# A change to a kernel

A Trainium2 kernel in Tile. Each change is traced through the code before it is run; then its result is given, and at the end why.

## The inputs

The reference program's inputs, by name, type and shape:

~~~text
x: float32 [32, 128, 32, 32]
L0_conv_weight: float32 [128, 128, 3, 3]
L0_conv_bias: float32 [128]
L1_conv_nin_w: float32 [128, 128]
L1_conv_bn1_g: float32 [128]
L1_conv_bn1_b: float32 [128]
L1_conv_bn1_m: float32 [128]
L1_conv_bn1_v: float32 [128]
L1_conv_in_proj_w: float32 [512, 128]
L1_conv_conv_w: float32 [256, 4]
L1_conv_conv_b: float32 [256]
L1_conv_x_proj_w: float32 [40, 256]
L1_conv_dt_proj_w: float32 [256, 8]
L1_conv_dt_proj_b: float32 [256]
L1_conv_A_log: float32 [256, 16]
L1_conv_D: float32 [256]
L1_conv_out_proj_w: float32 [128, 256]
L1_conv_nin2_w: float32 [128, 128]
L1_conv_bn2_g: float32 [128]
L1_conv_bn2_b: float32 [128]
L1_conv_bn2_m: float32 [128]
L1_conv_bn2_v: float32 [128]
L2_conv_conv1_w: float32 [8, 128]
L2_conv_conv1_b: float32 [8]
L2_conv_bn_g: float32 [8]
L2_conv_bn_b: float32 [8]
L2_conv_bn_m: float32 [8]
L2_conv_bn_v: float32 [8]
L2_conv_convh_w: float32 [128, 8]
L2_conv_convh_b: float32 [128]
L2_conv_convw_w: float32 [128, 8]
L2_conv_convw_b: float32 [128]
L2_conv_mlpx_w1: float32 [128, 128]
L2_conv_mlpx_b1: float32 [128]
L2_conv_mlpx_w2: float32 [128, 128]
L2_conv_mlpx_b2: float32 [128]
L2_conv_mlpy_w1: float32 [128, 128]
L2_conv_mlpy_b1: float32 [128]
L2_conv_mlpy_w2: float32 [128, 128]
L2_conv_mlpy_b2: float32 [128]
L2_conv_adjust_w: float32 [128, 256]
L2_conv_mx_in_w: float32 [512, 128]
L2_conv_mx_conv_w: float32 [256, 1, 4]
L2_conv_mx_conv_b: float32 [256]
L2_conv_mx_xproj_w: float32 [40, 256]
L2_conv_mx_dt_w: float32 [256, 8]
L2_conv_mx_dt_b: float32 [256]
L2_conv_mx_Alog: float32 [256, 16]
L2_conv_mx_D: float32 [256]
L2_conv_mx_out_w: float32 [128, 256]
L2_conv_my_in_w: float32 [512, 128]
L2_conv_my_conv_w: float32 [256, 1, 4]
L2_conv_my_conv_b: float32 [256]
L2_conv_my_xproj_w: float32 [40, 256]
L2_conv_my_dt_w: float32 [256, 8]
L2_conv_my_dt_b: float32 [256]
L2_conv_my_Alog: float32 [256, 16]
L2_conv_my_D: float32 [256]
L2_conv_my_out_w: float32 [128, 256]
L3_conv_pre_w: float32 [4, 128]
L3_conv_pre_b: float32 [4]
L3_conv_q_weights: float32 [2, 4, 3]
L3_conv_post_w: float32 [128, 4]
L3_conv_post_b: float32 [128]
~~~

## The kernel

This version passes the check below. Parts that the changes do not touch are left out, as marked.

~~~python
import math
from contextlib import ExitStack
import ml_dtypes
import numpy as np
import concourse.bacc as bacc
import concourse.bass as bass
import concourse.tile as tile
from concourse import mybir
from concourse.bass_utils import run_bass_kernel_spmd
F32 = mybir.dt.float32
BF16 = mybir.dt.bfloat16
AF = mybir.ActivationFunctionType
ALU = mybir.AluOpType
AX = mybir.AxisListType
PSUM = bass.MemoryType.PSUM
P = 128
S = 32
HW = S * S
L = S + 3
DS = 16
DTR = 8
NQ = 4
MAGIC = 12582912.0
TWO_PI = float(np.nextafter(np.float32(2.0 * math.pi), np.float32(0.0)))
VEC = [
# ... lines 26 to 32 left out
VI = {n: i for i, n in enumerate(VEC)}
V8 = ["L2_conv_conv1_b", "L2_conv_bn_g", "L2_conv_bn_b", "L2_conv_bn_m", "L2_conv_bn_v"]
def constants():
# ... lines 36 to 41 left out
    for t in range(16):
# ... lines 43 to 45 left out
        for k in range(16):
            d = sum(s * ((k >> (3 - w)) & 1) for w, s in enumerate(signs)) % 4
            start[t, k] = ((0, 1, 0, -1) if t < 8 else (1, 0, -1, 0))[d] / 8.0
    ez = np.array([[1 - 2 * ((k >> (3 - w)) & 1) for k in range(16)] * 2 for w in range(NQ)])
    small = np.zeros((16, 16 + 1 + 16 + 32))
# ... lines 51 to 55 left out
def halves(a):
    return np.stack([a[:P], a[P:]], axis=1)
def spread_projection(w):
    out = np.zeros((P, w.shape[1]), w.dtype)
    out[:DS] = w[DTR + DS :]
    out[32 : 32 + DS] = w[DTR : DTR + DS]
    for j in range(4):
        out[32 * j + DS : 32 * j + DS + DTR] = w[:DTR]
    return out
def spread_rate(w, b):
    out = np.zeros((P, 2 * P), w.dtype)
    for j in range(4):
        out[32 * j + DS : 32 * j + DS + DTR] = w.T
        out[32 * j + DS + DTR] = b
    return out
def ones_row():
    out = np.zeros((P, 1), np.float32)
    out[DS + DTR :: 32] = 1.0
    return out
def selectors():
    s = np.zeros((3, DS, DS, P), np.float32)
    for n in range(DS):
        s[:, n, n] = 1.0
    return s.reshape(3 * DS, DS, P).astype(ml_dtypes.bfloat16)
def mamba_arrays(in_w, conv_w, conv_b, xp_w, dt_w, dt_b, a_log, d, out_w, flips):
    ins = [in_w[:, ::-1] if f else in_w for f in flips]
    outs = [out_w[::-1] if f else out_w for f in flips]
    return {
        "uw": np.stack([w[: 2 * P].T for w in ins], axis=1),
        "zw": np.stack([w[2 * P :].T for w in ins], axis=1),
        "cw": conv_w.reshape(2 * P, 4).T.reshape(1, 4, 2 * P),
        "pv": halves(np.concatenate([conv_b[:, None], dt_b[:, None], d[:, None], a_log], axis=1)),
        "xw": halves(spread_projection(xp_w).T),
        "dw": spread_rate(dt_w, dt_b),
        "ow": np.stack([halves(w.T) for w in outs], axis=1),
    }
def layout(i):
    big, small = constants()
    g = lambda n: np.asarray(i[n])
    n = g("x").shape[0]
    out = {
# ... lines 97 to 118 left out
    for name, args, flips in (
        ("m1", [g("L1_conv_" + k) for k in keys1], (False, True)),
        ("mx", [g("L2_conv_mx_" + k) for k in keys2], (False,)),
        ("my", [g("L2_conv_my_" + k) for k in keys2], (False,)),
    ):
        for k, v in mamba_arrays(*args, flips).items():
            out[f"{name}_{k}"] = v
    return {k: np.ascontiguousarray(v) for k, v in out.items()}
def back(ap):
    step, count = ap.ap[-1]
    return bass.AP(ap.tensor, ap.offset + step * (count - 1), [*ap.ap[:-1], (-step, count)])
class Work:
    BUFS = {
        "uc": 4, "dt": 3, "du": 3, "dut": 2, "parts": 2, "dbl": 2, "cc": 3, "da": 5, "hh": 4,
        "bt": 2, "but": 3,
    }
    def __init__(self, pool):
        self.pool = pool
    def tile(self, shape, dtype, tag, name):
        return self.pool.tile(shape, dtype, tag=tag, name=name, bufs=self.BUFS.get(tag, 1))
class Mamba:
    def __init__(self, k, pool, name, variants):
        nc, d = k.nc, k.d
        self.zw = pool.tile([P, variants, 2 * P], F32, name=f"{name}_zw")
        self.xw = pool.tile([P, 2, P], F32, name=f"{name}_xw")
        self.dw = pool.tile([P, 2 * P], F32, name=f"{name}_dw")
        self.ow = pool.tile([P, variants, 2, P], F32, name=f"{name}_ow")
        self.pv = pool.tile([P, 2, 3 + DS], F32, name=f"{name}_pv")
        self.wc = pool.tile([P, variants, 4, 2 * P], F32, name=f"{name}_wc")
        self.na = pool.tile([P, 2, DS], F32, name=f"{name}_na")
        self.skip = pool.tile([P, 2, P], F32, name=f"{name}_skip")
        for key in ("zw", "xw", "dw", "ow", "pv"):
            nc.scalar.dma_start(getattr(self, key), d[f"{name}_{key}"])
        uw = k.work.tile([P, variants, 2 * P], F32, name=f"{name}_uw", tag="sz")
        nc.sync.dma_start(uw, d[f"{name}_uw"])
        for t in range(4):
            cw = k.work.tile([P, 2 * P], F32, name=f"{name}_cw{t}", tag="cc")
            nc.sync.dma_start(cw, d[f"{name}_cw"][:, t].to_broadcast([P, 2 * P]))
            for v in range(variants):
                nc.vector.tensor_tensor(self.wc[:, v, t], uw[:, v], cw, ALU.mult)
        nc.scalar.activation(self.na, self.pv[:, :, 3:], AF.Exp)
        nc.vector.tensor_scalar(self.na, self.na, -1.0, None, ALU.mult)
        for h in range(2):
            nc.vector.tensor_scalar(self.skip[:, h], k.ident, self.vec(2, h), None, ALU.mult)
    def vec(self, which, h):
        return self.pv[:, h, which : which + 1]
class Stage:
    def __init__(
        self, run, *, pe=0.0, act=0.0, pool=0.0, dve=0.0, takes=False, gap=1, at=0, when=lambda: True
    ):
        self.run, self.cost = run, (pe, act, pool, dve)
        self.takes, self.gap, self.at, self.when = takes, gap, at, when
class Direction:
    def __init__(self, k, m, v, taps, here, view, T, *, reverse=False, first=True, last=True, segment=None,
                 turned=False):
        self.turned = turned
        self.k, self.m, self.v, self.T = k, m, v, T
        self.taps, self.here, self.view = taps, here, view
        self.reverse, self.first, self.last, self.segment = reverse, first, last, segment
        self.uc, self.dt, self.du, self.dut = [None] * 2, [None] * 2, [None] * 2, [None] * 2
        self.ch = min(512, T)
        self.chunks = [slice(c, c + self.ch) for c in range(0, T, self.ch)]
        self.bl = min(P, T)
        self.nb = T // self.bl
        self.per = min(4, self.nb)
    def stages(self, at=0):
        k, m, v, T, ch = self.k, self.m, self.v, self.T, self.ch
        nc = k.nc
        n = len(self.chunks)
        blocks = [(h, c) for h in range(2) for c in range(n)]
        def new(tag):
            return k.work.tile([P, T], F32, tag=tag, name=tag)
        def project(h, c, part):
            def run():
                if (c, part) == (0, 0):
                    self.uc[h] = new("uc")
                if part == 0:
                    self.ps = k.mm(ch)
                    k.open += 1
                ps = self.ps
                for j in (2 * part, 2 * part + 1):
                    nc.tensor.matmul(
                        self.view(ps), m.wc[:, v, j, h * P : (h + 1) * P], self.taps(j, c),
                        start=(j == 0), stop=(j == 3),
                    )
                if part == 1:
                    k.open -= 1
                    k.later(
                        lambda: k.silu(self.uc[h][:, self.chunks[c]], ps, bias=m.vec(0, h)),
                        more=c + 1 < n,
                    )
            return run
        def small(c):
            def run():
                cs = self.chunks[c]
                ps = k.mm(ch)
                if c == 0:
                    self.dbl = new("dbl")
                for h in range(2):
                    nc.tensor.matmul(ps, m.xw[:, h], self.uc[h][:, cs], start=(h == 0), stop=(h == 1))
                k.later(
                    lambda: nc.scalar.activation(self.dbl[:, cs], ps, AF.Identity, bias=k.ones)
                )
            return run
        def keep():
            self.rows = k.dram.tile([DS, T], F32, tag="rows", name="rows")
            nc.sync.dma_start(self.rows, self.dbl[:DS])
        def turn():
# ... lines 227 to 233 left out
            self.bt = k.work.tile([P, self.nb, 32], F32, tag="bt", name="bt")
            k.later(
                lambda: nc.scalar.copy(
                    self.bt[: self.bl].rearrange("p b n -> p (b n)"), ps[: self.bl, : 32 * self.nb]
                )
            )
        def split():
            b = self.bt[: self.bl, :, :DS]
            self.three = k.work.tile([P, self.nb, 3, DS], BF16, tag="three", name="three")
            rest = k.work.tile([P, self.nb, DS], F32, tag="rest", name="rest")[: self.bl]
            three = self.three[: self.bl]
            nc.gpsimd.tensor_copy(three[:, :, 0], b)
            nc.gpsimd.tensor_tensor(rest, b, three[:, :, 0], ALU.subtract)
            nc.gpsimd.tensor_copy(three[:, :, 1], rest)
            nc.gpsimd.tensor_tensor(rest, rest, three[:, :, 1], ALU.subtract)
            nc.gpsimd.tensor_copy(three[:, :, 2], rest)
        def unturn():
            ps = k.psm.tile([P, T], BF16, tag="mm", name="mm")
            for b in range(self.nb):
                nc.tensor.matmul(
                    ps[: 3 * DS, b * self.bl : (b + 1) * self.bl],
                    self.three[: self.bl, b].rearrange("p j n -> p (j n)"),
                    k.half[: self.bl, : self.bl], start=True, stop=True, is_transpose=True,
                )
            self.parts = k.work.tile([3 * DS, T], BF16, tag="parts", name="parts")
            k.later(lambda: nc.scalar.copy(self.parts, ps[: 3 * DS]))
        taken = [
            Stage(project(h, c, part), pe=1.75, act=0.7 + 2.6 * part * c, takes=part == 0, at=at - 14)
            for h, c in blocks for part in range(2)
        ]
        small_ = [Stage(small(c), pe=1.75, act=0.6, takes=True, gap=1 if c else 3) for c in range(n)]
        return [
            *taken, *small_, Stage(keep, gap=2),
            Stage(turn, pe=0.9, act=0.4, takes=True), Stage(split, pool=1.8, gap=2),
            Stage(unturn, pe=0.9, act=1.0, takes=True, gap=2), *self.rates(0, at + 2),
        ]
    def rates(self, h, at=0):
# ... lines 271 to 273 left out
        def new(tag):
            return k.work.tile([P, T], F32, tag=tag, name=tag)
        def rate():
            self.dt[h], self.du[h] = new("dt"), new("du")
            t["relu"], t["w"] = new("relu"), new("w")
            k.rating = True
            for c, cs in enumerate(self.chunks):
                at = 32 * (2 * h + c)
                ps = k.mm(self.ch)
                nc.tensor.matmul(
                    ps, m.dw[at : at + 32, h * P : (h + 1) * P], self.dbl[at : at + 32, cs],
                    start=True, stop=True,
                )
                k.later(parted(cs, ps))
        def parted(cs, ps):
            def run():
                nc.scalar.activation(self.du[h][:, cs], ps, AF.Abs)
                nc.scalar.activation(t["relu"][:, cs], ps, AF.Relu)
            return run
        def expo():
            k.exps()
            nc.scalar.activation(self.du[h], self.du[h], AF.Exp, scale=-1.0)
        def rounded():
            nc.scalar.activation(t["w"], self.du[h], AF.Identity, bias=k.one)
            nc.scalar.activation(t["w"], t["w"], AF.Identity, bias=k.less)
        def log():
            k.exps()
            nc.scalar.activation(self.dt[h], self.du[h], AF.Ln, bias=k.one)
        def lost():
            nc.gpsimd.tensor_tensor(t["w"], t["w"], self.du[h], ALU.subtract)
        def whole(name, op, last=False):
            def run():
                nc.gpsimd.tensor_tensor(self.dt[h], self.dt[h], t[name], op)
                k.rating = not last
            return run
        def weighed():
            nc.gpsimd.tensor_tensor(self.du[h], self.dt[h], self.uc[h], ALU.mult)
        return [
            Stage(rate, pe=1.2, act=2.4, takes=True, at=at, when=lambda: not k.rating),
            Stage(expo, act=1.2, gap=2),
            Stage(rounded, act=2.3), Stage(log, act=1.2), Stage(lost, pool=2.4),
            Stage(whole("relu", ALU.add), pool=2.4), Stage(whole("w", ALU.subtract, True), pool=2.4),
            Stage(weighed, pool=2.4),
        ]
    def turns(self, h):
        k = self.k
        nc, B = k.nc, self.T // P
        def turn(g):
            def run():
                if g == 0:
                    self.dut[h] = k.work.tile([P, B, P], F32, tag="dut", name="dut")
                ps = k.mm()
                for b in range(4):
                    at = (4 * g + b) * P
                    nc.tensor.matmul(
                        ps[:, b * P : (b + 1) * P], self.du[h][:, at : at + P], k.ident,
                        start=True, stop=True, is_transpose=True,
                    )
                into = self.dut[h][:, 4 * g : 4 * g + 4].rearrange("p b d -> p (b d)")
                k.later(lambda: nc.scalar.copy(into, ps))
            return run
        return [Stage(turn(g), pe=0.5, act=0.6, takes=True) for g in range(B // 4)]
    def finish(self, h):
        k = self.k
        nc = k.nc
        def chunk(c, cs):
            def run():
                ps = k.mm(self.ch)
                parts = [self.back] if self.carry is None else [self.carry[:, h], self.back]
                todo = [
                    (part, b) for b in range(self.ch // self.bl) for part in parts
                ]
                for at, (part, b) in enumerate(todo):
                    nc.tensor.matmul(
                        ps[:, b * self.bl : (b + 1) * self.bl],
                        part[: self.bl, cs.start // self.bl + b], k.ident[: self.bl, : self.bl],
                        start=(at == 0), stop=(at == len(todo) - 1), is_transpose=True,
                    )
                z = self.sz[:, h, cs]
                k.later(lambda: nc.vector.tensor_tensor(z, ps, z, ALU.mult))
            return run
        return [Stage(chunk(c, cs), pe=0.9, dve=0.7, takes=True) for c, cs in enumerate(self.chunks)]
    def gates(self):
        k, m, T = self.k, self.m, self.T
        nc = k.nc
        def gate(h, c):
            def run():
                if h == 0 and c == 0:
                    self.sz = k.work.tile([P, 2, T], F32, tag="sz", name="sz")
                cs = self.chunks[c]
                ps = k.mm(self.ch)
                nc.tensor.matmul(
                    self.view(ps), m.zw[:, self.v, h * P : (h + 1) * P], self.here(c),
                    start=True, stop=True,
                )
                k.later(
                    lambda: k.silu(self.sz[:, h, cs], ps),
                    more=c + 1 < len(self.chunks),
                )
            return run
        return [
            Stage(gate(h, c), pe=0.9, act=0.6 + 2.6 * c, takes=True)
            for h in range(2) for c in range(len(self.chunks))
        ]
class Plan:
    SLOT = 3.3
    def __init__(self, k):
        self.k, self.streams = k, []
        self.credit = [0.0] * 4
    def add(self, stages, start, end):
        if stages:
            self.streams.append({"left": list(stages), "last": start - 1, "start": start, "end": end})
    def slot(self, i, steps):
        k = self.k
        self.credit = [min(c + self.SLOT - own, self.SLOT) for c, own in zip(self.credit, steps)]
        def slack(s):
            return (s["end"] - i) / sum(stage.gap for stage in s["left"])
        for s in sorted((s for s in self.streams if s["start"] <= i), key=slack):
            stage = s["left"][0]
            if i < max(stage.at, s["last"] + stage.gap):
                continue
            if stage.takes and k.open > 1 or not stage.when():
                continue
            if slack(s) > 1.2 and any(c > 0 and c_ <= 0 for c, c_ in zip(stage.cost, self.credit)):
                continue
            stage.run()
            self.credit = [c_ - c for c, c_ in zip(stage.cost, self.credit)]
            s["last"] = i
            s["left"].pop(0)
        late = [s for s in self.streams if s["left"] and s["end"] < i]
        assert not late, (i, [(s["start"], s["end"], len(s["left"])) for s in late])
        self.streams = [s for s in self.streams if s["left"]]
    def alone(self):
        k, i = self.k, 10**6
        while self.streams:
            for s in list(self.streams):
                if not k.sticky:
                    k.flush()
                s["left"].pop(0).run()
                if not s["left"]:
                    self.streams.remove(s)
            if not k.sticky:
                k.flush()
        k.flush()
class Steps:
    SLOTS = 2 * DS
    TURNED = (5, 8, 10, 13, 16, 18, 21, 24, 26, 29, 31)
    def __init__(self, k):
        self.k = k
        self.cc, self.da, self.hh, self.bu, self.but = {}, {}, {}, {}, {}
        self.sums = None
    def run(self, ways, plan):
        k = self.k
        steps = [(w, h, n) for w in ways for h in range(2) for n in range(DS)]
        self.steps = steps
        for i in range(3):
            self.load(i)
        for i in range(3):
            self.decay(i)
        self.spread(0)
        self.input(0)
        for i in range(len(steps) + 2):
            self.decay(i + 3)
            self.evict()
            if not k.sticky:
                k.flush()
            self.spread(i + 1)
            self.scan(i)
            self.input(i + 1)
            if self.has(i):
                plan.slot(i, self.load_of(i))
            self.scale(i + 4)
            self.weigh(i)
            self.add(i - 2)
            self.load(i + 3)
        self.evict()
        k.flush()
    def turned(self, i):
        return self.steps[i][0].turned and i % self.SLOTS in self.TURNED
    def load_of(self, i):
        n = (i - 2) % DS
        pe, act, pool, dve = 1.0, 1.15, 2.4, 2.3
        if n == 0:
            pe += 2.2
            act += 1.2
        if self.has(i + 1):
            pe += 1.0 if self.turned(i + 1) else 0.5
            dve += 0.0 if self.turned(i + 1) else 1.25
        if self.has(i + 4) and self.turned(i + 4):
            act += 2.5
        return pe, act, pool, dve
    def has(self, i):
        return 0 <= i < len(self.steps)
    def load(self, i):
        if not self.has(i):
            return
        k, (w, h, n) = self.k, self.steps[i]
        self.cc[i] = t = k.work.tile([P, w.T], F32, tag="cc", name="cc")
        k.nc.sync.dma_start(t, w.rows[n : n + 1].to_broadcast([P, w.T]))
    def decay(self, i):
        if not self.has(i):
            return
        k, (w, h, n) = self.k, self.steps[i]
        self.da[i] = t = k.work.tile([P, w.T], F32, tag="da", name="da")
        k.exps()
        k.nc.scalar.activation(t, w.dt[h], AF.Exp, scale=w.m.na[:, h, n : n + 1])
        if w.segment:
            k.nc.gpsimd.memset(t[:, 0 :: w.segment], 0.0)
    def spread(self, i):
        if not self.has(i):
            return
        k, (w, h, n) = self.k, self.steps[i]
        self.bu[i] = t = k.psb.tile([P, w.T], F32, tag="bu", name="bu")
        if self.turned(i):
            but = self.but.pop(i)
            for b in range(w.T // P):
                k.nc.tensor.matmul(
                    t[:, b * P : (b + 1) * P], but[:, b], k.ident,
                    start=True, stop=True, is_transpose=True,
                )
            return
        for cs in w.chunks:
            k.nc.tensor.matmul(t[:, cs], k.sel[:, n], w.parts[:, cs], start=True, stop=True)
    def scale(self, i):
        if not self.has(i) or not self.turned(i):
            return
        k, (w, h, n) = self.k, self.steps[i]
        self.but[i] = t = k.work.tile([P, w.T // P, P], F32, tag="but", name="but")
        for b in range(w.T // P):
            k.nc.scalar.activation(t[:, b], w.dut[h][:, b], AF.Copy, scale=w.bt[:, b, n : n + 1])
    def input(self, i):
        if not self.has(i) or self.turned(i):
            return
        k, (w, h, n) = self.k, self.steps[i]
        t = self.bu[i]
        k.nc.vector.tensor_tensor(t, w.du[h], t, ALU.mult)
    def scan(self, i):
        if not self.has(i):
            return
        k, (w, h, n) = self.k, self.steps[i]
        way = back if w.reverse else (lambda ap: ap)
        self.hh[i] = t = k.work.tile([P, w.T], F32, tag="hh", name="hh")
        k.nc.vector.tensor_tensor_scan(
            way(t), way(self.da.pop(i)), way(self.bu.pop(i)), 0.0, ALU.mult, ALU.add
        )
    def weigh(self, i):
        if not self.has(i):
            return
        k, (w, h, n) = self.k, self.steps[i]
        t = self.hh[i]
        k.nc.gpsimd.tensor_tensor(t, t, self.cc.pop(i), ALU.mult)
    def add(self, i):
        if not self.has(i):
            return
        k, (w, h, n) = self.k, self.steps[i]
        nc, m = k.nc, w.m
        t = self.hh.pop(i)
        blocks = [(b // w.per, b % w.per, slice(b * w.bl, (b + 1) * w.bl)) for b in range(w.nb)]
        if n == 0:
            self.y = [
                k.psy.tile([P, w.per, P], F32, tag=f"y{g}", name=f"y{g}") for g in range(w.nb // w.per)
            ]
            for g, b, at in blocks:
                nc.tensor.matmul(
                    self.y[g][: w.bl, b], w.uc[h][:, at], m.skip[:, h], start=(b == 0), stop=False
                )
        for g, b, at in blocks:
            nc.tensor.matmul(
                self.y[g][: w.bl, b], t[:, at], k.ident,
                start=False, stop=(n == DS - 1 and b == w.per - 1), is_transpose=True,
            )
        if n == DS - 1:
            self.sums = (w, h)
    def evict(self):
        if self.sums is None:
            return
        k, (w, h), self.sums = self.k, self.sums, None
        if not w.last:
            if h == 0:
                self.carry = k.work.tile([P, 2, w.nb, P], F32, tag="carry", name="carry")
            into = self.carry[:, h]
        else:
            w.back = into = k.work.tile([P, w.nb, P], F32, tag="back", name="back")
            w.carry = None if w.first else self.carry
        for g, y in enumerate(self.y):
            k.nc.scalar.copy(into[: w.bl, g * w.per : (g + 1) * w.per], y[: w.bl])
class Kernel:
    def __init__(self, tc, d, out):
        self.tc, self.nc, self.d, self.out = tc, tc.nc, d, out
        self.n = out.shape[0]
        self.waiting, self.open, self.sticky = [], 0, False
        self.plain = False
        self.rating = False
    def mm(self, cols=512):
        if len(self.waiting) + self.open > 1:
            self.flush()
        return self.psm.tile([P, cols], F32, tag="mm", name="mm")
    def silu(self, *args, **kw):
        self.nc.scalar.activation(*args, AF.Silu, **kw)
        self.plain = False
    def exps(self):
        if not self.plain:
            self.nc.scalar.preload_act_table_set("natural_log_exp_and_others")
        self.plain = True
    def later(self, read, more=False):
        self.waiting.append(read)
        self.sticky = more
    def flush(self):
        found, self.waiting, self.sticky = self.waiting, [], False
        for read in found:
            read()
    def group_stats(self, xt, pool, mv=None):
        nc = self.nc
        st = pool.tile([P, 2, 6], F32, tag="gn_st", name="gn_st")
        for j in range(2):
            nc.vector.bn_stats(st[:, j], xt[:, j * 512 : (j + 1) * 512])
        ag = pool.tile([P, 2], F32, tag="gn_ag", name="gn_ag")
        nc.vector.bn_aggr(ag, st.rearrange("p a b -> p (a b)"))
        if mv is None:
            mv = pool.tile([P, 2], F32, tag="gn_mv", name="gn_mv")
        ps = self.mm()
        nc.tensor.matmul(ps[:, 0:1], self.group, ag[:, 0:1], start=True, stop=True)
        nc.vector.tensor_copy(mv[:, 0:1], ps[:, 0:1])
        dv = pool.tile([P, 1], F32, tag="gn_dv", name="gn_dv")
        nc.vector.tensor_tensor(dv, ag[:, 0:1], mv[:, 0:1], ALU.subtract)
        nc.vector.scalar_tensor_tensor(dv, dv, dv, ag[:, 1:2], ALU.mult, ALU.add)
        ps = self.mm()
        nc.tensor.matmul(ps[:, 0:1], self.group, dv, start=True, stop=True)
        nc.scalar.activation(dv, ps[:, 0:1], AF.Sqrt, bias=self.eps)
        nc.vector.reciprocal(mv[:, 1:2], dv)
        return mv
    def normalize(self, out, xt, mv):
        self.nc.vector.tensor_scalar(out, xt, mv[:, 0:1], mv[:, 1:2], ALU.subtract, ALU.mult)
    def fold_bn(self, pool, name, g, b, m, v, rows, extra=None):
        nc = self.nc
        sc = pool.tile([rows, 1], F32, name=f"{name}_sc")
        sh = pool.tile([rows, 1], F32, name=f"{name}_sh")
        nc.scalar.activation(sc, v, AF.Sqrt, bias=self.eps[:rows])
        nc.vector.reciprocal(sc, sc)
        nc.vector.tensor_tensor(sc, sc, g, ALU.mult)
        if extra is None:
            nc.vector.tensor_tensor(sh, m, sc, ALU.mult)
            nc.vector.tensor_tensor(sh, b, sh, ALU.subtract)
        else:
            nc.vector.tensor_tensor(sh, extra, m, ALU.subtract)
            nc.vector.scalar_tensor_tensor(sh, sh, sc, b, ALU.mult, ALU.add)
        return sc, sh
    def stats_stages(self, xt, pool, mv):
        nc = self.nc
        t = {}
        def sums():
            st = pool.tile([P, 2, 6], F32, tag="gn_st", name="gn_st")
            for j in range(2):
                nc.vector.bn_stats(st[:, j], xt()[:, j * 512 : (j + 1) * 512])
            t["ag"] = pool.tile([P, 2], F32, tag="gn_ag", name="gn_ag")
            nc.vector.bn_aggr(t["ag"], st.rearrange("p a b -> p (a b)"))
        def mean():
            t["ps"] = self.mm()
            nc.tensor.matmul(t["ps"][:, 0:1], self.group, t["ag"][:, 0:1], start=True, stop=True)
            self.later(spread)
        def spread():
            nc.vector.tensor_copy(mv()[:, 0:1], t["ps"][:, 0:1])
            t["dv"] = pool.tile([P, 1], F32, tag="gn_dv", name="gn_dv")
            nc.vector.tensor_tensor(t["dv"], t["ag"][:, 0:1], t["ps"][:, 0:1], ALU.subtract)
            nc.gpsimd.tensor_tensor(t["dv"], t["dv"], t["dv"], ALU.mult)
            nc.gpsimd.tensor_tensor(t["dv"], t["dv"], t["ag"][:, 1:2], ALU.add)
        def variance():
            t["ps"] = self.mm()
            nc.tensor.matmul(t["ps"][:, 0:1], self.group, t["dv"], start=True, stop=True)
            self.later(deviation)
        def deviation():
            nc.vector.tensor_scalar(t["dv"], t["ps"][:, 0:1], 1e-5, None, ALU.add)
            nc.gpsimd.tensor_tensor(mv()[:, 1:2], t["dv"], self.power, ALU.pow)
        return [
            Stage(sums, dve=1.6), Stage(mean, pe=0.3, takes=True, gap=2),
            Stage(variance, pe=0.3, takes=True, gap=3),
        ]
    def run(self):
        tc, nc, d = self.tc, self.nc, self.d
        with ExitStack() as ctx:
            cst = ctx.enter_context(tc.tile_pool(name="cst", bufs=1))
            self.dram = ctx.enter_context(tc.tile_pool(name="dram", bufs=2, space=bass.MemoryType.DRAM))
            cbig = cst.tile([P, 2 * P], F32, name="cbig")
            nc.sync.dma_start(cbig, d["cbig"])
            self.group, self.ident = cbig[:, :P], cbig[:, P:]
            self.sel = cst.tile([3 * DS, DS, P], BF16, name="sel")
            nc.sync.dma_start(self.sel, d["sel"])
            self.half = cst.tile([P, P], BF16, name="half")
            nc.vector.tensor_copy(self.half, self.ident)
            self.ones = cst.tile([P, 1], F32, name="ones")
            nc.sync.dma_start(self.ones, d["ones"])
            self.vecs = cst.tile([P, len(VEC)], F32, name="vecs")
            nc.scalar.dma_start(self.vecs, d["vec"])
            self.eps = cst.tile([P, 1], F32, name="eps")
            nc.vector.memset(self.eps, 1e-5)
            self.one = cst.tile([P, 1], F32, name="one")
            nc.vector.memset(self.one, 1.0)
            self.less = cst.tile([P, 1], F32, name="less")
            nc.vector.memset(self.less, -1.0)
            self.power = cst.tile([P, 1], F32, name="power")
            nc.vector.memset(self.power, -0.5)
            self.stats = self.dram.tile([P, self.n, 2 * L + 2], F32, name="stats", bufs=1)
            self.x2 = self.dram.tile([self.n, P, HW], F32, name="x2", bufs=1)
            with ExitStack() as scans:
                self.work = Work(scans.enter_context(tc.tile_pool(name="work", bufs=1)))
                self.psm = scans.enter_context(tc.tile_pool(name="psm", bufs=2, space=PSUM))
                self.psb = scans.enter_context(tc.tile_pool(name="psb", bufs=2, space=PSUM))
                self.psy = scans.enter_context(tc.tile_pool(name="psy", bufs=1, space=PSUM))
                self.images()
                right = ctx.enter_context(tc.tile_pool(name="maps", bufs=1, side="right"))
                self.means = right.tile([P, self.n, 2 * L + 2], F32, name="means")
                nc.sync.dma_start(self.means, self.stats)
                self.maps = right.tile([P, self.n, 4 * S], F32, name="maps")
                self.attention(right)
            self.tail()
    def vec(self, name):
        i = VI[name]
        return self.vecs[:, i : i + 1]
    def images(self):
        tc, nc, d = self.tc, self.nc, self.d
        with ExitStack() as ctx:
            par = ctx.enter_context(tc.tile_pool(name="par", bufs=1))
            img = ctx.enter_context(tc.tile_pool(name="img", bufs=2))
            w0 = par.tile([P, 9, P], F32, name="w0")
            nc.sync.dma_start(w0, d["w0"])
            nin = par.tile([P, 2, P], F32, name="nin")
# ... lines 700 to 705 left out
            xpad = par.tile([P, S + 2, S + 2], F32, name="xpad")
            nc.gpsimd.memset(xpad, 0.0)
            hpads = []
            for j in range(2):
                hpads.append(par.tile([P, HW + 6], F32, name=f"hpad{j}"))
# ... lines 711 to 713 left out
            def layer0(im):
                hpad = im.hpad
                def load():
                    im.xt = img.tile([P, HW], F32, tag="xt", name="xt")
                    nc.sync.dma_start(
                        im.xt, d["x"][im.idx : im.idx + 1].rearrange("a p l -> p (a l)")
                    )
                    im.mv = img.tile([P, 2], F32, tag="gn_mv", name="gn_mv")
                def normalized(out, x):
                    mr = im.mv[:, 0:1]
                    nc.gpsimd.tensor_tensor(mr, mr, im.mv[:, 1:2], ALU.mult)
                    nc.gpsimd.tensor_tensor(mr, mr, self.less, ALU.mult)
                    nc.scalar.activation(out, x, AF.Identity, bias=mr, scale=im.mv[:, 1:2])
                def pad():
                    normalized(
                        xpad[:, 1 : S + 1, 1 : S + 1], im.xt.rearrange("p (h w) -> p h w", w=S)
                    )
                def conv(c, row):
                    def run():
                        if row == 0:
                            im.ps = self.mm()
                            self.open += 1
                        for jj in range(3):
                            nc.tensor.matmul(
                                im.ps.rearrange("p (h w) -> p h w", w=S), w0[:, 3 * row + jj],
                                xpad[:, 16 * c + row : 16 * c + row + 16, jj : jj + S],
                                start=(row == 0 and jj == 0), stop=(row == 2 and jj == 2),
                            )
                        if row == 2:
                            self.open -= 1
                            self.later(added(c, im.ps))
                    return run
                def added(c, ps):
                    xc = im.xt[:, c * 512 : (c + 1) * 512]
                    return lambda: nc.vector.scalar_tensor_tensor(
                        xc, ps, self.vec("L0_conv_bias"), xc, ALU.add, ALU.add
                    )
                def normal():
                    im.g2 = img.tile([P, HW], F32, tag="tmp", name="g2")
                    normalized(im.g2, im.xt)
                def inner(c):
                    def run():
                        ps = self.mm()
                        nc.tensor.matmul(
                            ps, nin[:, 0], im.g2[:, c * 512 : (c + 1) * 512], start=True, stop=True
                        )
                        self.later(
                            lambda: nc.scalar.activation(
                                hpad[:, 3 + c * 512 : 3 + (c + 1) * 512], ps, AF.Relu,
                                bias=bn[0][1], scale=bn[0][0],
                            )
                        )
                    return run
                stats = self.stats_stages(lambda: im.xt, img, lambda: im.mv)
                return [
                    Stage(load), *stats, Stage(pad, act=1.2, gap=2),
                    *(Stage(conv(c, r), pe=2.6, takes=r == 0) for c in range(2) for r in range(3)),
                    *stats, Stage(normal, act=1.2, gap=2),
                    *(Stage(inner(c), pe=0.9, act=0.8, takes=True) for c in range(2)),
                ]
            def way_out(im, w):
                def run(c):
                    def run():
                        cs = slice(c * 512, (c + 1) * 512)
                        if w.v == 0 and c == 0:
                            im.o = img.tile([P, HW], F32, tag="tmp", name="o")
                        ps = self.mm()
                        for h in range(2):
                            nc.tensor.matmul(
                                ps, m.ow[:, w.v, h], w.sz[:, h, cs], start=(h == 0), stop=(h == 1)
                            )
                        into = im.o[:, cs]
                        had = into if w.v else im.hpad[:, 3 + c * 512 : 3 + (c + 1) * 512]
                        self.later(
                            lambda: nc.vector.scalar_tensor_tensor(
                                into, ps, 0.25, had, ALU.mult, ALU.add
                            )
                        )
                    return run
                return [Stage(run(c), pe=1.75, dve=0.7, takes=True, gap=2 - c) for c in range(2)]
            def end(im):
                def inner(c):
                    def run():
                        cs = slice(c * 512, (c + 1) * 512)
                        ps = self.mm()
                        nc.tensor.matmul(ps, nin[:, 1], im.o[:, cs], start=True, stop=True)
                        self.later(
                            lambda: nc.scalar.activation(
                                im.o[:, cs], ps, AF.Relu, bias=bn[1][1], scale=bn[1][0]
                            )
                        )
                    return run
                def total():
                    nc.gpsimd.tensor_tensor(im.xt, im.xt, im.o, ALU.add)
                    nc.sync.dma_start(
                        self.x2[im.idx : im.idx + 1].rearrange("a p l -> p (a l)"), im.xt
                    )
                    im.st = img.tile([P, 2 * L + 2], F32, tag="means", name="st")
                    nc.gpsimd.memset(im.st, 0.0)
                def rows():
                    nc.vector.tensor_reduce(
                        im.st[:, 3:L], im.xt.rearrange("p (h w) -> p h w", w=S), AX.X, ALU.add
                    )
                def columns():
                    nc.vector.tensor_reduce(
                        im.st[:, L + 3 : 2 * L], im.xt.rearrange("p (h w) -> p w h", w=S),
                        AX.X, ALU.add,
                    )
                def means():
                    st, mv = im.st, im.st[:, 2 * L :]
                    both = st[:, : 2 * L].rearrange("p (a l) -> p a l", a=2)[:, :, 3:]
                    nc.vector.tensor_scalar(both, both, 1.0 / S, mv[:, 0:1], ALU.mult, ALU.subtract)
                    nc.vector.tensor_scalar(both, both, mv[:, 1:2], None, ALU.mult)
                    nc.sync.dma_start(self.stats[:, im.idx], st)
# ... lines 828 to 840 left out
                        def taps(t, c, hp=im.hpad, r=r):
                            at = (6 - t if r else t) + c * 512
                            return hp[:, at : at + 512]
                        def here(c, hp=im.hpad):
                            return hp[:, 3 + c * 512 : 3 + (c + 1) * 512]
# ... lines 846 to 879 left out
    def attention(self, right):
        tc, nc, d = self.tc, self.nc, self.d
        T = self.n * S
        ch = min(512, T)
        per = ch // S
        with ExitStack() as ctx:
            par = ctx.enter_context(tc.tile_pool(name="par2", bufs=1))
            ms = [Mamba(self, par, "mx", 1), Mamba(self, par, "my", 1)]
            c1 = par.tile([P, 8], F32, name="c1")
            nc.sync.dma_start(c1, d["c1"])
            vec8 = par.tile([8, len(V8)], F32, name="vec8")
            nc.sync.dma_start(vec8, d["vec8"])
            chw = par.tile([8, 2, P], F32, name="chw")
            nc.sync.dma_start(chw, d["chw"])
            mlp = self.work.tile([P, 4, P], F32, tag="but", name="mlp")
# ... lines 895 to 903 left out
            both8 = self.work.tile([8, 2, T], F32, tag="carry", name="g8")
            for a, m in enumerate(ms):
                def taps(t, c, a=a):
                    return self.means[:, c * per : (c + 1) * per, a * L + t : a * L + t + S]
# ... lines 908 to 918 left out
            def maps(a):
                def part(c, cs):
                    def run():
                        ps = self.mm(ch)
                        nc.tensor.matmul(ps, chw[:, a], g8s[a][:, cs], start=True, stop=True)
                        nc.scalar.activation(
                            self.maps[:, c * per : (c + 1) * per, a * S : (a + 1) * S],
                            view(ps), AF.Sigmoid, bias=biases[a],
                        )
                    return run
                return [Stage(part(c, cs), pe=0.9, act=0.7, takes=True) for c, cs in chunks]
            def out(a):
                axis = "xy"[a]
                t = {}
                def gate(c, cs):
                    if c == 0:
                        t[1] = self.work.tile([P, T], F32, tag="dbl", name="t1")
                    ps = self.mm(ch)
                    for h in range(2):
                        nc.tensor.matmul(
                            ps, ms[a].ow[:, 0, h], ways[a].sz[:, h, cs], start=(h == 0), stop=False
                        )
                    nc.tensor.matmul(ps, chw[:, a], g8s[a][:, cs], start=False, stop=True)
                    self.later(
                        lambda: nc.scalar.activation(t[1][:, cs], ps, AF.Sigmoid, bias=biases[a])
                    )
                def inner(c, cs):
                    if c == 0:
                        t[2] = self.work.tile([P, T], F32, tag="relu", name="t2")
                    ps = self.mm(ch)
                    nc.tensor.matmul(ps, mlp[:, 2 * a], t[1][:, cs], start=True, stop=True)
                    self.later(
                        lambda: nc.scalar.activation(
                            t[2][:, cs], ps, AF.Gelu, bias=self.vec(f"L2_conv_mlp{axis}_b1")
                        )
                    )
                def outer(c, cs):
                    ps = self.mm(ch)
                    nc.tensor.matmul(ps, mlp[:, 2 * a + 1], t[2][:, cs], start=True, stop=True)
                    self.later(
                        lambda: nc.scalar.activation(
                            self.maps[:, c * per : (c + 1) * per, (2 + a) * S : (3 + a) * S],
                            view(ps), AF.Identity, bias=self.vec(f"L2_conv_mlp{axis}_b2"),
                        )
                    )
# ... lines 964 to 986 left out
    def sine(self, pool, name, turns, rows, cols):
        nc = self.nc
        k = pool.tile([rows, cols], F32, name=name)
        nc.vector.tensor_scalar(k, turns, MAGIC, None, ALU.add)
        nc.vector.tensor_scalar(k, k, MAGIC, None, ALU.subtract)
        nc.vector.tensor_tensor(turns, turns, k, ALU.subtract)
        nc.scalar.activation(turns, turns, AF.Sin, scale=TWO_PI)
    def circuit(self, keep, pool):
        nc, d = self.nc, self.d
        small = keep.tile([16, 65], F32, name="csmall")
        nc.sync.dma_start(small, d["csmall"])
        signs, offset, start, ez = small[:NQ, 0:16], small[:, 16:17], small[:, 17:33], small[:NQ, 33:65]
        pre = pool.tile([NQ, P], F32, name="pre")
        nc.sync.dma_start(pre, d["pre"])
        preb = pool.tile([NQ, 1], F32, name="preb")
        nc.sync.dma_start(preb, d["preb"])
        post = pool.tile([NQ, P], F32, name="post")
        nc.sync.dma_start(post, d["post"])
        qw = pool.tile([16, 2 * NQ, 3], F32, name="qw")
        nc.sync.dma_start(qw.rearrange("p a b -> p (a b)"), d["qw"].to_broadcast([16, 24]))
        self.wt = keep.tile([P, 16], F32, name="wt")
# ... lines 1008 to 1010 left out
        self.wb = keep.tile([16, 1], F32, name="wb")
# ... lines 1012 to 1014 left out
        self.wz = keep.tile([32, P], F32, name="wz")
# ... lines 1016 to 1019 left out
        ang = pool.tile([16, 6, g], F32, name="ang")
# ... lines 1021 to 1028 left out
        u = pool.tile([16, 6, g], F32, name="u")
        for at, (x, y, neg) in enumerate(
            ((ca, ct, 1), (sa, ct, 1), (sa, ct, -1), (cb, st, 1), (cb, st, -1), (sb, st, 1))
        ):
            nc.vector.scalar_tensor_tensor(u[:, at], x, float(neg), y, ALU.mult, ALU.mult)
        nsb = pool.tile([16, g], F32, name="nsb")
# ... lines 1035 to 1040 left out
        state = pool.tile([16, 2, 16], F32, name="state_in")
        nc.vector.memset(state, 0.0)
        nc.vector.tensor_copy(state[:, 0], start)
        for layer in range(2):
            for w in range(NQ):
                gate = layer * NQ + w
                new = pool.tile([16, 2, 16], F32, name=f"state_{layer}_{w}")
# ... lines 1048 to 1066 left out
            for w in range(NQ):
                target = (w + layer % (NQ - 1) + 1) % NQ
                new = pool.tile([16, 2, 16], F32, name=f"cnot_{layer}_{w}")
                def pick(t, cbit, tbit):
                    v = t.rearrange("p r (a b c d) -> p r a b c d", a=2, b=2, c=2)
                    key = [slice(None)] * 6
                    key[2 + w], key[2 + target] = cbit, tbit
                    return v[tuple(key)]
# ... lines 1075 to 1078 left out
        self.ut = keep.tile([16, 32], F32, name="ut")
        nc.vector.tensor_copy(self.ut, state.rearrange("p r k -> p (r k)"))
    def tail(self):
        tc, nc, d = self.tc, self.nc, self.d
        with ExitStack() as ctx:
            par = ctx.enter_context(tc.tile_pool(name="par3", bufs=1))
            img = ctx.enter_context(tc.tile_pool(name="img3", bufs=3))
            self.psm = ctx.enter_context(tc.tile_pool(name="psm3", bufs=2, space=PSUM))
            psl = ctx.enter_context(tc.tile_pool(name="psl3", bufs=3, space=PSUM))
            adj = par.tile([P, 2, P], F32, name="adj")
# ... lines 1089 to 1092 left out
            for i in range(self.n):
                xt = img.tile([P, HW], F32, tag="xt", name="xt")
                nc.sync.dma_start(xt, self.x2[i])
                sah, saw, xx, xy = (self.maps[:, i, q * S : (q + 1) * S] for q in range(4))
                rh = img.tile([P, HW], F32, tag="rh", name="rh")
                rw = img.tile([P, HW], F32, tag="rw", name="rw")
                nc.vector.tensor_tensor(grid(rh), rows(sah), cols(xy), ALU.mult)
                nc.vector.tensor_tensor(grid(rw), cols(saw), rows(xx), ALU.mult)
                xn = img.tile([P, HW], F32, tag="xn", name="xn")
                self.normalize(xn, xt, self.means[:, i, 2 * L :])
                for c in range(2):
                    cs = slice(c * 512, (c + 1) * 512)
                    ps = psl.tile([P, 512], F32, tag="adj", name="adj_ps")
# ... lines 1106 to 1110 left out
                xn = img.tile([P, HW], F32, tag="xn", name="xn4")
                self.normalize(xn, xt, mv)
                kk = img.tile([16, HW], F32, tag="kk", name="kk")
                rr = img.tile([16, HW], F32, tag="rr", name="rr")
                sq = img.tile([32, HW], F32, tag="sq", name="sq")
                for c in range(2):
                    cs = slice(c * 512, (c + 1) * 512)
                    ps = psl.tile([P, 512], F32, tag="q", name="q_ps")
# ... lines 1119 to 1125 left out
                for c in range(2):
                    cs = slice(c * 512, (c + 1) * 512)
                    ps = psl.tile([P, 512], F32, tag="q", name="psi_ps")
                    nc.tensor.matmul(ps[:32], self.ut, rr[:, cs], start=True, stop=True)
                    nc.scalar.activation(sq[:, cs], ps[:32], AF.Square)
                for c in range(2):
                    cs = slice(c * 512, (c + 1) * 512)
                    ps = psl.tile([P, 512], F32, tag="q", name="out_ps")
# ... lines 1134 to 1138 left out
def build(arrays):
    nc = bacc.Bacc("TRN2", target_bir_lowering=False, num_devices=1)
    d = {
        k: nc.dram_tensor(f"in_{k}", v.shape, mybir.dt.from_np(v.dtype), kind="ExternalInput").ap()
        for k, v in arrays.items()
    }
    out = nc.dram_tensor("out", arrays["x"].shape, F32, kind="ExternalOutput").ap()
    with tile.TileContext(nc) as tc:
        Kernel(tc, d, out).run()
    return nc
def kernel(**inputs):
    arrays = layout(inputs)
    nc = build(arrays)
    r = run_bass_kernel_spmd(nc, [{f"in_{k}": v for k, v in arrays.items()}], core_ids=[0])
    n = arrays["x"].shape[0]
    return np.asarray(r.results[0]["out"]).reshape(n, P, S, S)
~~~

## The check

Each version is built for the chip and then run in the instruction-level simulator with its race detector on. The run must end, and the outputs must be finite and agree with the reference within bounds. A version can fail by a data race, a semaphore race, a deadlock, NaN or inf, wrong values, a read of memory that it has not written, or a refusal by the build. The simulator fills memory that was never written with NaN and refuses most reads of bytes that still belong to an earlier tile. Tile gives a tile its slot at its first write; tiles of one tag take their slots in the order in which the code first writes them, while other ready work may be reordered; a deadlock over slots is found when the kernel is built. The race detector takes semaphore waits and drains, with what follows from them, as order. Queue order serves between TensorE's matmuls and transposes, except in the row-tile case below; on another engine it does not order a compute instruction's write after an earlier compute instruction's read, whatever the distance. It also counts as data races, when nothing orders them, two engines on one PSUM bank and 32-partition quadrant, reads included; two matmuls from different row tiles of one tiling mode into one bank and quadrant; and two Pool instructions in which different Q7 cores both read or both write the same 16 partitions, the cores being counted from each operand's start partition. A wait on an engine's compute instruction covers its earlier compute instructions. Most reads of SBUF or PSUM bytes last written under another tensor's name are refused, padding included.

## Change 1, to the kernel above

~~~diff
--- before.py
+++ after.py
@@ -164,10 +164,11 @@
         return self.pv[:, h, which : which + 1]
 class Stage:
     def __init__(
-        self, run, *, pe=0.0, act=0.0, pool=0.0, dve=0.0, takes=False, gap=1, at=0, when=lambda: True
+        self, run, *, pe=0.0, act=0.0, pool=0.0, dve=0.0, takes=False, gap=1, at=0, when=lambda: True,
+        pair=None,
     ):
         self.run, self.cost = run, (pe, act, pool, dve)
-        self.takes, self.gap, self.at, self.when = takes, gap, at, when
+        self.takes, self.gap, self.at, self.when, self.pair = takes, gap, at, when, pair
 class Direction:
     def __init__(self, k, m, v, taps, here, view, T, *, reverse=False, first=True, last=True, segment=None,
                  turned=False):
@@ -258,7 +259,8 @@
             self.parts = k.work.tile([3 * DS, T], BF16, tag="parts", name="parts")
             k.later(lambda: nc.scalar.copy(self.parts, ps[: 3 * DS]))
         taken = [
-            Stage(project(h, c, part), pe=1.75, act=0.7 + 2.6 * part * c, takes=part == 0, at=at - 14)
+            Stage(project(h, c, part), pe=1.75, act=0.7 + 2.6 * part * c, takes=part == 0, at=at - 14,
+                  pair=(self, "uc", h))
             for h, c in blocks for part in range(2)
         ]
         small_ = [Stage(small(c), pe=1.75, act=0.6, takes=True, gap=1 if c else 3) for c in range(n)]
@@ -372,7 +374,7 @@
                 )
             return run
         return [
-            Stage(gate(h, c), pe=0.9, act=0.6 + 2.6 * c, takes=True)
+            Stage(gate(h, c), pe=0.9, act=0.6 + 2.6 * c, takes=True, pair=(self, "sz", h))
             for h in range(2) for c in range(len(self.chunks))
         ]
 class Plan:
@@ -380,6 +382,7 @@
     def __init__(self, k):
         self.k, self.streams = k, []
         self.credit = [0.0] * 4
+        self.pair = None
     def add(self, stages, start, end):
         if stages:
             self.streams.append({"left": list(stages), "last": start - 1, "start": start, "end": end})
@@ -394,9 +397,13 @@
                 continue
             if stage.takes and k.open > 1 or not stage.when():
                 continue
+            if stage.takes and self.pair not in (None, stage.pair) and slack(s) > 0.8:
+                continue
             if slack(s) > 1.2 and any(c > 0 and c_ <= 0 for c, c_ in zip(stage.cost, self.credit)):
                 continue
             stage.run()
+            if stage.pair:
+                self.pair = stage.pair if k.open or k.single else None
             self.credit = [c_ - c for c, c_ in zip(stage.cost, self.credit)]
             s["last"] = i
             s["left"].pop(0)
@@ -407,13 +414,11 @@
         k, i = self.k, 10**6
         while self.streams:
             for s in list(self.streams):
-                if not k.sticky:
-                    k.flush()
+                k.flush(False)
                 s["left"].pop(0).run()
                 if not s["left"]:
                     self.streams.remove(s)
-            if not k.sticky:
-                k.flush()
+            k.flush(False)
         k.flush()
 class Steps:
     SLOTS = 2 * DS
@@ -435,8 +440,7 @@
         for i in range(len(steps) + 2):
             self.decay(i + 3)
             self.evict()
-            if not k.sticky:
-                k.flush()
+            k.flush(False)
             self.spread(i + 1)
             self.scan(i)
             self.input(i + 1)
@@ -561,12 +565,12 @@
     def __init__(self, tc, d, out):
         self.tc, self.nc, self.d, self.out = tc, tc.nc, d, out
         self.n = out.shape[0]
-        self.waiting, self.open, self.sticky = [], 0, False
+        self.waiting, self.open, self.single = [], 0, None
         self.plain = False
         self.rating = False
     def mm(self, cols=512):
-        if len(self.waiting) + self.open > 1:
-            self.flush()
+        if len(self.waiting) + self.open + bool(self.single) > 1:
+            self.flush(not self.waiting)
         return self.psm.tile([P, cols], F32, tag="mm", name="mm")
     def silu(self, *args, **kw):
         self.nc.scalar.activation(*args, AF.Silu, **kw)
@@ -576,10 +580,16 @@
             self.nc.scalar.preload_act_table_set("natural_log_exp_and_others")
         self.plain = True
     def later(self, read, more=False):
-        self.waiting.append(read)
-        self.sticky = more
-    def flush(self):
-        found, self.waiting, self.sticky = self.waiting, [], False
+        if more:
+            self.single = read
+        else:
+            self.waiting += [self.single, read] if self.single else [read]
+            self.single = None
+    def flush(self, all=True):
+        found, self.waiting = self.waiting, []
+        if all and self.single:
+            found.append(self.single)
+            self.single = None
         for read in found:
             read()
     def group_stats(self, xt, pool, mv=None):
~~~

### Trace

1. The diff, hunk by hunk.
- `Stage.__init__`: new field `pair`, trace-time only.
- `taken` stages: `pair=(self, "uc", h)`; they take "mm" tiles and write `uc[h]`.
- `gates` stages: `pair=(self, "sz", h)`; "mm" tiles, writes of `sz`.
- `Plan.__init__`: `self.pair = None`.
- `Plan.slot`: a taking stage outside the held pair is skipped while slack exceeds 0.8; `self.pair` is set after a pair stage.
- `Plan.alone`, `Steps.run`: `if not k.sticky: k.flush()` becomes `k.flush(False)`.
- `Kernel.__init__`: `sticky` becomes `single`.
- `mm`: counts `single`; calls `self.flush(not self.waiting)`. Pool `psm`, tag "mm", `bufs=2`.
- `later`, `flush`: a `more` read is parked in `single` until the next plain read or a full flush.
No engine instruction, shape, tag or pool size is added. The order of emission changes, but no operand or tile shape does, so operand legality and space need no check.

2. Can `self.single = read` overwrite a parked read and lose a silu? `more=c + 1 < n` is set only in `project` and `gate`. With `T` = 1024, n = 2, and only c = 0 parks. A parking `gate` calls `k.mm` first; `project` calls it in part 0 and parks in part 1. Let W, O, S be the waiting count, `open` and `single`.
- `gate` with S = 1 from another stream, W = 0, O = 0: the sum is 1, so no flush. The matmul follows, then `later(more=True)` would overwrite the parked read.
- The guard is `stage.takes and self.pair not in (None, stage.pair) and slack(s) > 0.8`. After a parking stage `self.pair` is that stage's pair, because `k.single` is set. A foreign gate is skipped unless its slack is 0.8 or less.
- Slack is `(end - i) / sum(gaps left)`. A gate with c = 0 has at least its c = 1 stage left. With two stages left, slack 0.8 or less means end − i ≤ 1. Before that point any slack at or under 1.2 already bypasses the credit test, so a gate reaches it only after being held repeatedly.
The stream windows (`Plan.add` arguments) are in left-out lines 846 to 879 and 964 to 986.

3. A project and a gate interleaved. `project(h, 0, 0)` sets `k.open` = 1 and the pair to (w, "uc", h). Part 1 has `takes` false, so it always passes the guard; it parks the silu and keeps the pair. `project(h, 1, 0)` calls `mm` with S = 1, sum 1, and takes the second slot; O = 1. Part 1 runs `later(more=False)`: waiting becomes [silu c0, silu c1], `single` is None, and the pair is released as O = 0. The next `flush(False)` emits both. In the reverse order, a gate parks first and a foreign `project(h, 0, 0)` is held by the guard. The harmful order is a project open, then a foreign gate parking, then part 1 parking; the gate is held there too, since the pair was set at part 0. All three close on the guard line while slack stays above 0.8.

4. `Plan.alone` has no pair guard. It runs one stage per stream in turn, with `k.flush(False)` before each. With one stream: project(0,0,0), project(0,0,1) parks, project(0,1,0), project(0,1,1) releases both; nothing is overwritten. With two streams in lock step, A part 0 and B part 0 give O = 2, A part 1 parks, and B part 1 would overwrite it, leaving 512 columns of `uc[0]` unwritten. The old code would survive this, because it appended. Whether `alone` ever holds two parking streams with two chunks depends on the left-out `add` calls. In `attention`, `T = self.n * S` and `ch = min(512, T)`, so nothing parks there unless the batch exceeds 16 images.

5. Can a third "mm" tile be written while two are unread, so that its writer waits on a release behind it? Cases at `mm`:
- W=0, O=0, S=1: no flush; one slot is free.
- W=1, S=1: `flush(False)` emits the waiting read; S holds one slot, the new tile takes the other.
- W=0, O=1, S=1: `flush(True)` emits the parked read; O holds one slot.
- W=2: both are emitted, S being None or retained with one slot left over.
- W=1, O=1, S=1: three tiles would already be live. A plain `later` leaves S empty, and the `mm` of an opening stage or of a `gate` flushes the waiting read first; a part 1 parking lowers O in the same stage, and if O was 2 then W = 0, because the second opening's `mm` flushed and no taking stage runs at O = 2. It does not arise.
- O=2: `stage.takes and k.open > 1` holds the stage back.
At most one other tile is unread at each `mm`.

6. `unturn` calls `k.psm.tile([P, T], BF16, tag="mm")` directly, with no flush. In a slot, W = 0 after `flush(False)`. The risk is S = 1 and O = 1, both slots held, with `k.open > 1` false. That state is the pair's own c = 1 part 0, so `self.pair` is set and `unturn` (`takes=True`, pair None) is skipped while slack exceeds 0.8. Ten or so stages of its stream remain then, so the margin rests on the window. If it slipped through, its matmuls would wait on TensorE ahead of part 1's matmuls; the parked silu's tile is complete and is released once that silu runs, though ScalarE work queued before it could still close a cycle. The guard line makes this unlikely.

7. Does a consumer now come before its parked producer? `uc[h]` c0 is first read by `small(c)`. The last project stage is (h=1, c=1, part 1), a plain `later`, so `single` is empty and the next `flush(False)` emits the silus before `small(0)`, which has `gap=3`. For `sz`, `gate(1, 1)` likewise ends plain; `finish` reads `z` much later. A foreign plain `later` also moves the parked read into waiting, which only emits it earlier. The final `k.flush()` in `Steps.run` and `alone` has `all=True`.

8. The removed `sticky` hold used to delay every waiting read; they are now emitted at the next `flush(False)`, always after their matmuls. `rate` (W=0, S=1): the first `mm` does not flush, its `later` gives W=2, and the second `mm` emits both. First writes of "uc" and "sz" tiles keep their order, since a pair completes before the next tile's silu. Tile derives the semaphores from the traced accesses, so no hand-written wait is lost.

9. `assert not late`: the guard delays taking stages. A pair lasts four stages for a project and two for a gate, and is released at `stage.pair if k.open or k.single else None`. A stale pair can stay when `k.open` belongs to `conv`, until the next pair stage runs. Then streams drift to slack 0.8, and from there each advances one stage per gap. With r stages left and end − i near 0.8r, the stream would overrun for r above about five, so this matters if a hold lasts long. A stale pair needs `conv` open across a pair's last stage, and `conv` row 0 is itself a taking stage held by the guard. Short holds cost a few slots.

10. Weighing. No fault is certain on the printed lines. Possible ones, by rank: the lateness assert at build time (step 9), an overwritten `single` giving unwritten `uc` or `sz` columns (steps 2, 4), a slot cycle at `unturn` (step 6). All depend on left-out windows. The riskiest new access is `self.single = read`, closed in `slot` by `if stage.takes and self.pair not in (None, stage.pair) and slack(s) > 0.8`. The forecast is a pass, with moderate confidence.

Verdict before the run: it passes the check (chance of passing: 62 in 100).

### Result

The version passed the check. It also gave the right result on a Trainium2 chip.

## Why change 1 passed

A near version read memory that it had not written, or went out of bounds:

~~~text
RuntimeError: Attempt to read data for sbuf tensor dbl_1228 (id: 188) accessed memory that's potentially conflicting with
  - dbl_256 (line 138, 
~~~

From that version to this one:

~~~diff
--- before.py
+++ after.py
@@ -404,5 +404,5 @@
             stage.run()
             if stage.pair:
-                self.pair = stage.pair if k.open or k.sticky else None
+                self.pair = stage.pair if k.open or k.single else None
             self.credit = [c_ - c for c, c_ in zip(stage.cost, self.credit)]
             s["last"] = i
@@ -415,11 +415,9 @@
         while self.streams:
             for s in list(self.streams):
-                if not k.sticky:
-                    k.flush()
+                k.flush(False)
                 s["left"].pop(0).run()
                 if not s["left"]:
                     self.streams.remove(s)
-            if not k.sticky:
-                k.flush()
+            k.flush(False)
         k.flush()
 class Steps:
@@ -443,6 +441,5 @@
             self.decay(i + 3)
             self.evict()
-            if not k.sticky:
-                k.flush()
+            k.flush(False)
             self.spread(i + 1)
             self.scan(i)
@@ -569,10 +566,10 @@
         self.tc, self.nc, self.d, self.out = tc, tc.nc, d, out
         self.n = out.shape[0]
-        self.waiting, self.open, self.sticky = [], 0, False
+        self.waiting, self.open, self.single = [], 0, None
         self.plain = False
         self.rating = False
     def mm(self, cols=512):
-        if len(self.waiting) + self.open > 1:
-            self.flush()
+        if len(self.waiting) + self.open + bool(self.single) > 1:
+            self.flush(not self.waiting)
         return self.psm.tile([P, cols], F32, tag="mm", name="mm")
     def silu(self, *args, **kw):
@@ -584,8 +581,14 @@
         self.plain = True
     def later(self, read, more=False):
-        self.waiting.append(read)
-        self.sticky = more
-    def flush(self):
-        found, self.waiting, self.sticky = self.waiting, [], False
+        if more:
+            self.single = read
+        else:
+            self.waiting += [self.single, read] if self.single else [read]
+            self.single = None
+    def flush(self, all=True):
+        found, self.waiting = self.waiting, []
+        if all and self.single:
+            found.append(self.single)
+            self.single = None
         for read in found:
             read()
~~~

The weak spot is a deferred PSUM read that a later stage needs. `small(c)` defers its write of `self.dbl[:, cs]` through `k.later`. `Stage(keep, gap=2)` then reads `self.dbl[:DS]` without calling `mm`, so it relies on the flush at the top of each step.

The rule comes from the code and the message: where an earlier tile held the slot, a read traced before its write finds the earlier tile's bytes, and the simulator refuses most such reads.

In the near version, `later` appends to one list and sets `self.sticky = more`, and `if not k.sticky: k.flush()` holds that whole list. A `gate` with c = 0 that follows `small` in one slot can therefore hold back the `dbl` write, when that is the only read waiting at its `mm`. `self.pair` stays set on `k.sticky`, so foreign taking stages, whose `mm` would flush two waiting reads, are skipped while their slack exceeds 0.8. The reader then meets `dbl_1228` still holding bytes of `dbl_256`, an earlier tile of the two-slot tag. The message does not name the reader; `keep` is likely, and the stream windows are left out.

The original kernel had the same hold but no pair guard, so a foreign `mm` or plain `later` likely ended it in time; it passes the check, but this reason was not tested.

Here `if more: self.single = read` parks only the silu, and the unconditional `k.flush(False)` emits the `dbl` write one step after `small`, a slot before `keep`.

The trace in hindsight. Step 8 came closest: waiting reads go out at the next `flush(False)`. It never tied this to `dbl` and `keep`, and step 10 ranked the lateness assert first and the overwritten `single` second, with no entry for a late `dbl` write.

Step 6, "In a slot, W = 0", is false after the first stream: earlier streams of that slot can leave 1 or 2 reads waiting.

Step 9, "r above about five", is false: with gaps of 1, lateness needs end − i < r − 2, first met at r = 11. Its point that the guard holds `conv` row 0 does not rule out a stale pair: row 0 can open while `self.pair` is None, and a pair that then starts and ends before row 2 would stay set through `k.open`. For the same reason step 6 is wrong that S = 1 with O = 1 is only the pair's own c = 1 part 0: an open `conv` and a parked `project` silu would give it too, though the pair is still set there and `unturn` is still skipped while its slack exceeds 0.8.

Steps 2, 4, 6 and 9 rested on left-out windows. The run settles them for the tested inputs: no late assert, no lost silu, no cycle at `unturn`.

To carry over. When a change to a trace-time scheduler alters what delays the flush of deferred writes, list each deferred write and its first reader. Check that a flush is certain between them, above all where the reading stage relies only on its `gap` and never flushes itself.
